# A change to a kernel

A Trainium2 kernel in Tile for eight cores. Each change is traced through the code before it is run; then its result is given, and at the end why.

## The inputs

From the reference program:

~~~python
kernel_name = 'mk_conv_preact_d2_conv_nchw512_d85425'
~~~

The reference program's inputs, by name, type and shape, before any split over the cores:

~~~text
x: bfloat16 [16, 512, 64, 64]
L0_conv_K_w: bfloat16 [49, 512]
L0_conv_K_b: bfloat16 [49]
L0_conv_conv0_w: bfloat16 [512, 512]
L0_conv_conv0_b: bfloat16 [512]
L0_conv_ln_w: bfloat16 [512, 7, 7]
L0_conv_ln_b: bfloat16 [512, 7, 7]
L0_conv_conv1_w: bfloat16 [512, 512]
L0_conv_conv1_b: bfloat16 [512]
L1_conv_weights1: bfloat16 [64, 64, 64, 64]
L1_conv_weights2: bfloat16 [64, 64, 64, 64]
~~~

## The kernel

This version passes the check below. Parts that the changes do not touch are left out, as marked.

~~~python
import numpy as np
import ml_dtypes
import concourse.tile as tile
import concourse.bass as bass
from concourse import mybir
from concourse.libnrt import PhysicalAddress, get_dma_mask_from_physical, logical_to_physical_core_id
BF = mybir.dt.bfloat16
F32 = mybir.dt.float32
ALU = mybir.AluOpType
ACTF = mybir.ActivationFunctionType
AX = mybir.AxisListType
NB = 2
def input_shard_spec():
    return {"x": (("core_a", "core_b", "hbm"), None, None, None)}
def ch64(blk, u):
    if blk == 0:
        return 448 * u
    return 64 + 128 * (blk - 1) + 64 * u
def kx_list():
    out = []
    for r in range(8):
        out += [4 * r + 1 + j for j in range(4)]
        out += [(64 - ((4 * r + 4) & 31)) & 63] + [61 - 4 * r + j for j in range(3)]
    assert sorted(out) == list(range(64))
    return np.array(out)
def dft_tables():
    w = np.arange(64)
    u = np.arange(32)
    th = 2 * np.pi * np.outer(w, u) / 64
    c, s = np.cos(th), np.sin(th)
    alt = np.cos(np.pi * w)
    BD = np.zeros((2, 64, 2, 2, 32))
    for h in range(2):
        BD[h, :, h, 0] = c
        BD[h, :, h, 1] = -s
# ... lines 36 to 41 stand in the diff
    M2[0, 1, :, :, 0] = S
    M2[0, 0, :, :, 1] = -S
    M2[0, 1, :, :, 1] = C
    M2[1, 0, :, :, 0] = C
# ... lines 46 to 56 stand in the diff
        M4[h, 1, :, h] = -2 * s.T
        M4[h, 0, 0, h] = 1
        M4[h, 1, 0, h] = alt
    M4 *= 0.5 / 4096
    tabs = [BD.reshape(128, 128)] + [M2[i].reshape(128, 128) for i in range(3)]
    tabs += [M3.reshape(128, 128), M4.reshape(128, 128) * 64.0, np.eye(128)]
    return np.stack(tabs, axis=1).reshape(128, -1).astype(ml_dtypes.bfloat16)
# ... lines 64 to 86 stand in the diff
    of = outs[0].rearrange("b c h w -> b c (h w)")
    ctab = nc.inline_tensor(dft_tables(), name="ctab")
    ftab = nc.inline_tensor(f32_tables(), name="ftab")
    phis = np.zeros((8, 128, 1), np.float32)
    phis[7] = 1
    ptab = nc.inline_tensor(phis, name="ptab")
    from contextlib import ExitStack
    with ExitStack() as st:
# ... lines 95 to 101 stand in the diff
        mp = E(tc.psum_pool(name="mp", bufs=4))
# ... lines 103 to 108 stand in the diff
                if k == 0:
                    for u in range(2):
# ... lines 111 to 144 stand in the diff
        for i, nm in enumerate(("L0_conv_ln_w", "L0_conv_ln_b")):
            src = ins[nm].rearrange("c i j -> c (i j)")
            for u in range(2):
                nc.scalar.dma_start(out=lnp[64 * u:64 * u + 64, i, 0, :], in_=src[448 * u:448 * u + 64, :])
# ... lines 149 to 158 stand in the diff
                t = sp.tile([ap2.shape[0], 2, 64], BF, name="cols")
                nc.vector.tensor_copy(t[:], ap2.rearrange("p (a c) -> p a c", c=64)[:, 0:8:7, :])
                return t[:].rearrange("p a b -> p (a b)")
            return ap2[:, ch64(blk, 0):ch64(blk, 0) + 128]
        pb = bank(BF, 1024)
# ... lines 164 to 214 stand in the diff
                for j in range(8):
                    nc.vector.bn_stats(bs[:, j, :], xt[b][:, k, j * 512:(j + 1) * 512])
                mv = sp.tile([128, 2], F32, name="mv")
# ... lines 218 to 243 stand in the diff
                for k in range(4):
                    for hf in range(2):
                        nc.tensor.matmul(pk[64 * hf:64 * hf + 64, :], lhsT=kws[:, k, :], rhs=xt[b][:, k, (2 * j + hf) * 512:(2 * j + hf + 1) * 512], start=(k == 0), stop=(k == 3))
                nc.scalar.copy(ky[:, j, :], pk[:])
# ... lines 248 to 254 stand in the diff
            nc.tensor.matmul(pq[:, 0:1], lhsT=PSW, rhs=mneg[:], start=True, stop=True)
            al = sp.tile([128, 4], F32, name="al")
            nc.vector.tensor_tensor(out=al[:, 0:1], in0=pq[:, 0:1], in1=mneg[:], op=ALU.min)
            nc.vector.tensor_tensor(out=al[:, 1:2], in0=al[:, 0:1], in1=mneg[:], op=ALU.subtract)
            nc.scalar.activation(al[:, 2:3], al[:, 1:2], ACTF.Exp)
            nc.vector.tensor_tensor(out=al[:, 3:4], in0=al[:, 2:3], in1=zz[:], op=ALU.mult)
            pq2 = bank()
            nc.tensor.matmul(pq2[:, 0:1], lhsT=PSW, rhs=al[:, 3:4], start=True, stop=True)
            zt = sp.tile([128, 1], F32, name="zt")
            nc.vector.tensor_tensor(out=zt[:], in0=pq2[:, 0:1], in1=al[:, 3:4], op=ALU.add)
            nc.vector.reciprocal(zt[:], zt[:])
# ... lines 266 to 278 stand in the diff
                pb = bank(BF, 1024)
                for hf in range(2):
# ... lines 281 to 307 stand in the diff
            nc.vector.bn_stats(b6[:], f0[:])
            m2 = sp.tile([128, 2], F32, name="m2")
            nc.vector.bn_aggr(m2[:], b6[:])
            nc.vector.scalar_tensor_tensor(out=m2[:, 1:2], in0=m2[:, 0:1], scalar=m2[:, 0:1], in1=m2[:, 1:2], op0=ALU.mult, op1=ALU.add)
            pl = bank()
            nc.tensor.matmul(pl[:, 0:2], lhsT=ONE, rhs=m2[:], start=True, stop=True)
            ls = sp.tile([128, 4], F32, name="ls")
            nc.vector.tensor_copy(ls[:, 0:2], pl[:, 0:2])
            nc.vector.tensor_tensor(out=ls[:, 2:3], in0=ls[:, 0:1], in1=ls[:, 0:1], op=ALU.mult)
            nc.vector.tensor_tensor(out=ls[:, 2:3], in0=ls[:, 1:2], in1=ls[:, 2:3], op=ALU.subtract)
            nc.scalar.activation(ls[:, 3:4], ls[:, 2:3], ACTF.Sqrt, bias=eps[:, 0:1])
            nc.vector.reciprocal(ls[:, 3:4], ls[:, 3:4])
            nc.vector.tensor_scalar(out=f0[:], in0=f0[:], scalar1=ls[:, 0:1], scalar2=ls[:, 3:4], op0=ALU.subtract, op1=ALU.mult)
            nc.vector.tensor_tensor(out=f0[:], in0=f0[:], in1=lnp[:, 0, :, :].rearrange("p a b -> p (a b)"), op=ALU.mult)
            nc.vector.tensor_tensor(out=f0[:], in0=f0[:], in1=lnp[:, 1, :, :].rearrange("p a b -> p (a b)"), op=ALU.add)
# ... lines 323 to 418 stand in the diff
                for j in range(8):
                    nc.tensor.transpose(pb[:, j * 128:j * 128 + 128], Zs[:, jp * 8 + j, :], ID)
                zT = rp.tile([128, 8, 128], BF, name="zT", tag="T2", bufs=4, offset=83968)
                nc.vector.tensor_copy(zT[:].rearrange("p a b -> p (a b)"), pb[:])
                for jj in range(2):
                    px = bank()
                    for j in range(4):
                        uu = jp * 8 + jj * 4 + j
                        nc.tensor.matmul(px[:, j * 128:(j + 1) * 128], lhsT=zT[:, jj * 4 + j, :], rhs=M2[1 if uu == 0 else 0], start=True, stop=True)
                    src = px[:].rearrange("p (k rs ri) -> p rs k ri", k=4, ri=2)
                    k0 = jp * 8 + jj * 4
                    if jj % 2:
                        nc.scalar.copy(Xv[:, :, k0:k0 + 4, b, :], src)
                    else:
                        nc.vector.tensor_copy(Xv[:, :, k0:k0 + 4, b, :], src)
# ... lines 434 to 437 left out
        def spectral(Xr, Ys):
            Xv = Xr[:].rearrange("p r (f b) -> p r f b", b=4)
            Yv = Ys[:].rearrange("p r (f b) -> p f r b", b=4)
            Wv = Ws[:].rearrange("p s k o -> p (s k) o")
            for f0 in range(0, 264, 16):
                nf = min(16, 264 - f0)
                pa = [bank() for _ in range(2)]
                for f in range(nf):
                    for s in range(2):
                        ps_ = slice(64 * s, 64 * s + 64)
                        nc.tensor.matmul(pa[s][ps_, f * 32:f * 32 + 32], lhsT=Wv[ps_, f0 + f, :], rhs=Xv[ps_, :, f0 + f, :], start=True, stop=True)
                for s in range(2):
                    ps_ = slice(64 * s, 64 * s + 64)
                    src = pa[s][ps_, 0:nf * 32].rearrange("p (f r b) -> p f r b", r=8, b=4)
                    if s:
                        nc.scalar.mul(Yv[ps_, f0:f0 + nf, :, :], src, 1.0 / 64)
                    else:
                        nc.vector.tensor_scalar(out=Yv[ps_, f0:f0 + nf, :, :], in0=src, scalar1=1.0 / 64, scalar2=None, op0=ALU.mult)
        def inv(b, Yr):
# ... lines 457 to 460 left out
            Vs = rp.tile([128, 64, 2, 32], BF, name="Vs", tag="big0", offset=67584)
            Vw = Vs[:].rearrange("p h ri u -> p u ri h")
            for jp in range(4):
                pb = bank(BF, 1024)
# ... lines 465 to 468 left out
                if jp == 0:
                    pb2 = bank(BF, 1024)
                    nc.tensor.transpose(pb2[:, 0:128], Yv[:, 32, :], ID)
                    yN = sp.tile([128, 128], BF, name="yN")
                    nc.vector.tensor_copy(yN[:], pb2[:, 0:128])
                for jj in range(2):
                    pv = bank()
                    for j in range(4):
                        uu = jp * 8 + jj * 4 + j
                        if uu == 0:
                            nc.tensor.matmul(pv[:, 0:64], lhsT=yT[:, 0, :], rhs=M3[:, 0:64], start=True, stop=True)
                            nc.tensor.matmul(pv[:, 64:128], lhsT=yN[:], rhs=M3[:, 0:64], start=True, stop=True)
                        else:
                            nc.tensor.matmul(pv[:, j * 128:(j + 1) * 128], lhsT=yT[:, jj * 4 + j, :], rhs=M3, start=True, stop=True)
                    src = pv[:].rearrange("p (k ri h) -> p k ri h", k=4, ri=2)
                    k0 = jp * 8 + jj * 4
                    if jj % 2:
# ... lines 486 to 555 stand in the diff
~~~

## The check

Each version is built for the chip and then run in the instruction-level simulator with its race detector on. The run must end, and the outputs must be finite and agree with the reference within bounds. A version can fail by a data race, a semaphore race, a deadlock, NaN or inf, wrong values, a read of memory that it has not written, or a refusal by the build. The simulator fills memory that was never written with NaN and refuses most reads of bytes that still belong to an earlier tile. Tile gives a tile its slot at its first write; tiles of one tag take their slots in the order in which the code first writes them, while other ready work may be reordered; a deadlock over slots is found when the kernel is built. The race detector takes semaphore waits and drains, with what follows from them, as order. Queue order serves between TensorE's matmuls and transposes, except in the row-tile case below; on another engine it does not order a compute instruction's write after an earlier compute instruction's read, whatever the distance. It also counts as data races, when nothing orders them, two engines on one PSUM bank and 32-partition quadrant, reads included; two matmuls from different row tiles of one tiling mode into one bank and quadrant; and two Pool instructions in which different Q7 cores both read or both write the same 16 partitions, the cores being counted from each operand's start partition. A wait on an engine's compute instruction covers its earlier compute instructions. Most reads of SBUF or PSUM bytes last written under another tensor's name are refused, padding included.

## Change 1, to the kernel above

~~~diff
--- before.py
+++ after.py
@@ -36,6 +36,7 @@
         BD[h, :, h, 1, 0] = alt
     kx = kx_list()
     ph = 2 * np.pi * np.outer(np.arange(64), kx) / 64
+    perm = np.array([8 * (i % 8) + i // 8 for i in range(64)])
     M2 = np.zeros((3, 2, 64, 64, 2))
     C, S = np.cos(ph), np.sin(ph)
     M2[0, 0, :, :, 0] = C
@@ -46,11 +47,13 @@
     M2[1, 0, :, :, 1] = -S
     M2[2, 1, :, :, 0] = C
     M2[2, 1, :, :, 1] = -S
+    M2 = M2[:, :, perm]
     M3 = np.zeros((64, 2, 2, 64))
     M3[:, 0, 0] = C.T
     M3[:, 1, 0] = -S.T
     M3[:, 0, 1] = S.T
     M3[:, 1, 1] = C.T
+    M3 = M3[..., perm]
     M4 = np.zeros((2, 2, 32, 2, 64))
     for h in range(2):
         M4[h, 0, :, h] = 2 * c.T
@@ -64,23 +67,15 @@
 def f32_tables():
     p = np.arange(128)
     G = (p[:, None] // 16 == p[None, :] // 16) / 16.0
-    H = ((p[:, None] % 32) // 16 == (p[None, :] % 32) // 16) / 64.0
     P = (p[:, None] == (p[None, :] + 64) % 128) * 1.0
     ONE = np.ones((128, 128)) / 128.0
-    mk = np.zeros((128, 4))
-    mk[:, 0] = (p // 32) % 2 == 0
-    mk[:, 1] = (p // 32) % 2 == 1
+    G8 = (p[:, None] // 16 == np.arange(8)[None]) * 8.0
+    MK = (p[:, None] % 4 == np.arange(4)[None]) * 1.0
     SEL = np.zeros((128, 49))
     for o in range(49):
         SEL[o, o] = 1
         SEL[64 + o, o] = 1
-    Gs = [G]
-    for u in range(2):
-        c = np.arange(64 * u, 64 * u + 64).reshape(2, 1, 32)
-        Gs.append(G[:, np.broadcast_to(c, (2, 2, 32)).reshape(-1)])
-    for i in range(4):
-        Gs.append(G[:, np.tile(np.arange(32 * i, 32 * i + 32), 4)])
-    return np.concatenate([H, P, ONE, mk, SEL] + Gs, axis=1).astype(np.float32)
+    return np.concatenate([G, P, ONE, G8, MK, SEL], axis=1).astype(np.float32)
 def kernel(tc, ins, outs):
     nc = tc.nc
     xf = ins["x"].rearrange("b c h w -> b c (h w)")
@@ -95,7 +90,7 @@
         E = st.enter_context
         cp = E(tc.sbuf_pool(name="consts", bufs=1))
         xp = E(tc.sbuf_pool(name="xp", bufs=1))
-        up = E(tc.sbuf_pool(name="up", bufs=2))
+        up = E(tc.sbuf_pool(name="up", bufs=1))
         sp = E(tc.sbuf_pool(name="small", bufs=2))
         rp = E(tc.sbuf_pool(name="rp", bufs=1))
         cvp = E(tc.psum_pool(name="cv", bufs=4))
@@ -103,6 +98,19 @@
         dp = E(tc.tile_pool(name="stg", bufs=1, space=bass.MemoryType.DRAM))
         def bank(dt=F32, n=512):
             return mp.tile([128, n], dt, name="mb", tag="mb")
+        pid = nc.sync.partition_id()
+        xcd = [[dp.tile([128, 72, 64], BF, name=f"xc{b}{k}") for k in range(4)] for b in range(NB)]
+        frd = [[dp.tile([128, 16, 56], BF, name=f"fr{b}{k}") for k in range(4)] for b in range(NB)]
+        stg = [dp.tile([8, 128, 4096], BF, name=f"s{i}") for i in range(8)]
+        ub = [up.tile([128, 8, 8, 64], BF, name=f"U{i}") for i in range(2)]
+        db = [up.tile([128, 8, 56], BF, name=f"Dc{i}") for i in range(2)]
+        zer = cp.tile([128, 4, 64], BF, name="zer")
+        nc.vector.memset(zer[:], 0.0)
+        def pads():
+            for b in range(NB):
+                for k in range(4):
+                    for r0 in (0, 68):
+                        nc.sync.dma_start(out=xcd[b][k][:, r0:r0 + 4, :], in_=zer[:])
         xt = [xp.tile([128, 4, 4096], BF, name=f"x{b}") for b in range(NB)]
         def load_x(b):
             for k in range(4):
@@ -111,34 +119,29 @@
                         nc.sync.dma_start(out=xt[b][64 * u:64 * u + 64, 0, :], in_=xf[b, ch64(0, u):ch64(0, u) + 64, :])
                 else:
                     nc.sync.dma_start(out=xt[b][:, k, :], in_=xf[b, ch64(k, 0):ch64(k, 0) + 128, :])
+        load_x(0)
         tab = cp.tile([128, 7, 128], BF, name="tab")
         nc.scalar.dma_start(out=tab[:], in_=ctab[:].rearrange("p (a b) -> p a b", b=128))
-        ft = cp.tile([128, 10 * 128 + 4 + 49], F32, name="ft")
+        ft = cp.tile([128, 3 * 128 + 8 + 4 + 49], F32, name="ft")
         nc.scalar.dma_start(out=ft[:], in_=ftab[:])
-        load_x(0)
         BD, M2, M3, M4, ID = tab[:, 0, :], [tab[:, 1 + i, :] for i in range(3)], tab[:, 4, :], tab[:, 5, :], tab[:, 6, :]
-        H, PSW, ONE = [ft[:, i * 128:(i + 1) * 128] for i in range(3)]
-        mkE, mkO = ft[:, 384:385], ft[:, 385:386]
-        SEL = ft[:, 388:437]
-        GV = [ft[:, 437 + i * 128:437 + (i + 1) * 128] for i in range(7)]
-        kwn = rp.tile([64, 512], BF, name="kwn", offset=58368)
+        G, PSW, ONE = [ft[:, i * 128:(i + 1) * 128] for i in range(3)]
+        G8, MK, SEL = ft[:, 384:392], ft[:, 392:396], ft[:, 396:445]
+        kwn = rp.tile([64, 512], BF, name="kwn", offset=75776)
         nc.vector.memset(kwn[:], 0.0)
         nc.scalar.dma_start(out=kwn[0:49, :], in_=ins["L0_conv_K_w"][:, :])
-        wn = [rp.tile([128, 4, 512], BF, name=f"wn{i}", offset=50176 + 4096 * i) for i in range(2)]
+        wn = [rp.tile([128, 4, 512], BF, name=f"wn{i}", offset=67584 + 4096 * i) for i in range(2)]
         for i, nm in enumerate(("L0_conv_conv0_w", "L0_conv_conv1_w")):
             for u in range(2):
                 nc.scalar.dma_start(out=wn[i][64 * u:64 * u + 64, 0, :], in_=ins[nm][448 * u:448 * u + 64, :])
             nc.scalar.dma_start(out=wn[i][:, 1:4, :], in_=ins[nm][64:448, :].rearrange("(k p) c -> p k c", p=128))
-        brow0 = rp.tile([1, 2, 512], BF, name="brow0", offset=59392)
+        brow0 = rp.tile([1, 2, 512], BF, name="brow0", offset=76800)
         for i, nm in enumerate(("L0_conv_conv0_b", "L0_conv_conv1_b")):
             nc.scalar.dma_start(out=brow0[:, i, :], in_=ins[nm].rearrange("(a c) -> a c", a=1))
-        brow = cp.tile([1, 512], BF, name="brow")
-        nc.vector.tensor_copy(brow[:, 0:128].rearrange("p (a c) -> p a c", c=64), brow0[:, 0, :].rearrange("p (a c) -> p a c", c=64)[:, 0:8:7, :])
-        nc.vector.tensor_copy(brow[:, 128:512], brow0[:, 0, 64:448])
-        brow1 = cp.tile([1, 8, 2, 2, 32], BF, name="brow1")
-        for j in range(8):
-            c0 = ch64(j // 2, j % 2)
-            nc.vector.tensor_copy(brow1[:, j, :, :, :], brow0[:, 1, c0:c0 + 64].rearrange("p (a c) -> p a c", a=2).unsqueeze(2).broadcast_to([1, 2, 2, 32]))
+        brow = cp.tile([1, 2, 512], BF, name="brow")
+        for i in range(2):
+            nc.vector.tensor_copy(brow[:, i, 0:128].rearrange("p (a c) -> p a c", c=64), brow0[:, i, :].rearrange("p (a c) -> p a c", c=64)[:, 0:8:7, :])
+            nc.vector.tensor_copy(brow[:, i, 128:512], brow0[:, i, 64:448])
         ones = cp.tile([1, 64], BF, name="ones")
         nc.vector.memset(ones[:], 1.0)
         lnp = cp.tile([128, 2, 4, 49], BF, name="lnp")
@@ -149,10 +152,6 @@
             nc.scalar.dma_start(out=lnp[:, i, 1:4, :], in_=src[64:448, :].rearrange("(k p) f -> p k f", p=128))
         eps = cp.tile([128, 1], F32, name="eps")
         nc.vector.memset(eps[:], 1e-5)
-        I32 = cp.tile([128, 32], BF, name="I32")
-        for q in range(4):
-            nc.vector.tensor_copy(I32[32 * q:32 * q + 32, :], ID[32 * q:32 * q + 32, 32 * q:32 * q + 32])
-        load_x(1)
         kwT = cp.tile([128, 4, 64], BF, name="kwT")
         def cols(ap2, blk):
             if blk == 0:
@@ -164,51 +163,42 @@
         for k in range(4):
             nc.tensor.transpose(pb[:, k * 64:k * 64 + 64], cols(kwn[:], k), ID[0:64, 0:64])
         nc.vector.tensor_copy(kwT[:].rearrange("p a b -> p (a b)"), pb[:, 0:256])
-        wT0 = rp.tile([128, 4, 512], BF, name="wT0", offset=79872)
-        wT1 = rp.tile([128, 4, 8, 2, 2, 32], BF, name="wT1", offset=83968)
+        wT = [rp.tile([128, 4, 512], BF, name=f"wT{i}", offset=83968 + 4096 * i) for i in range(2)]
         for i in range(2):
             for k in range(4):
                 pb = bank(BF, 1024)
                 for ob in range(4):
                     nc.tensor.transpose(pb[:, ob * 128:ob * 128 + 128], cols(wn[i][:, ob, :], k), ID)
-                if i == 0:
-                    nc.vector.tensor_copy(wT0[:, k, :], pb[:, 0:512])
-                else:
-                    pv = pb[:, 0:512].rearrange("p (j c) -> p j c", c=32)
-                    wv = wT1[:, k].rearrange("p j a d c -> p (j a) d c")
-                    for d in range(2):
-                        nc.vector.tensor_copy(wv[:, :, d, :], pv)
-        pid = nc.sync.partition_id()
+                nc.vector.tensor_copy(wT[i][:, k, :], pb[:, 0:512])
         phi = cp.tile([128, 1], F32, name="phi")
         nc.sync.dma_start(out=phi[:], in_=ptab[bass.ds(pid, 1), :, :].rearrange("a p c -> (a p) c"))
         Ws = rp.tile([128, 8, 33, 64], BF, name="Ws", offset=0)
         row4 = nc.sync.snap((64 - ((pid * 4 + 4) % 32)) % 64, min_val=0, max_val=60)
         OC = 8
-        def spectral_weights():
-            for oc in range(64 // OC):
-                raw = rp.tile([128, OC, 8, 64], BF, name="raw", tag="raw", bufs=2, offset=33792)
-                for s in range(2):
-                    src = ins[f"L1_conv_weights{s + 1}"]
-                    ps_ = slice(64 * s, 64 * s + 64)
-                    os_ = slice(oc * OC, oc * OC + OC)
-                    nc.sync.dma_start(out=raw[ps_, :, 0:4, :], in_=src[:, os_, bass.ds(pid * 4 + 1, 4), :])
-                    nc.sync.dma_start(out=raw[ps_, :, 4:5, :], in_=src[:, os_, bass.ds(row4, 1), :])
-                    nc.sync.dma_start(out=raw[ps_, :, 5:8, :], in_=src[:, os_, bass.ds(61 - pid * 4, 3), :])
-                g = nc.gpsimd
-                df = sp.tile([128, OC, 64], F32, name="df", bufs=1)
-                p3 = sp.tile([128, OC, 64], BF, name="p3", bufs=1)
-                p4 = sp.tile([128, OC, 64], BF, name="p4", bufs=1)
-                g.tensor_tensor(out=df[:], in0=raw[:, :, 3, :], in1=raw[:, :, 4, :], op=ALU.subtract)
-                g.tensor_scalar(out=df[:], in0=df[:], scalar1=phi[:, 0:1], scalar2=None, op0=ALU.mult)
-                g.tensor_tensor(out=p3[:], in0=raw[:, :, 4, :], in1=df[:], op=ALU.add)
-                g.tensor_tensor(out=p4[:], in0=raw[:, :, 3, :], in1=df[:], op=ALU.subtract)
-                for s in range(8):
-                    part = p3[:] if s == 3 else p4[:] if s == 4 else raw[:, :, 7 - s, :]
-                    ov = Ws[:, s, :, oc * OC:(oc + 1) * OC].rearrange("p k o -> p o k")
-                    g.tensor_tensor(out=ov[:, :, 1:33], in0=raw[:, :, s, 1:33], in1=part[:, :, 63:31:-1], op=ALU.add)
-                    g.tensor_tensor(out=ov[:, :, 0:1], in0=raw[:, :, s, 0:1], in1=part[:, :, 0:1], op=ALU.add)
+        def spectral_weights(oc, g):
+            raw = rp.tile([128, OC, 8, 64], BF, name="raw", tag="raw", bufs=2, offset=50688)
+            for s in range(2):
+                src = ins[f"L1_conv_weights{s + 1}"]
+                ps_ = slice(64 * s, 64 * s + 64)
+                os_ = slice(oc * OC, oc * OC + OC)
+                nc.sync.dma_start(out=raw[ps_, :, 0:4, :], in_=src[:, os_, bass.ds(pid * 4 + 1, 4), :])
+                nc.sync.dma_start(out=raw[ps_, :, 4:5, :], in_=src[:, os_, bass.ds(row4, 1), :])
+                nc.sync.dma_start(out=raw[ps_, :, 5:8, :], in_=src[:, os_, bass.ds(61 - pid * 4, 3), :])
+            df = sp.tile([128, OC, 64], F32, name="df", bufs=1)
+            p3 = sp.tile([128, OC, 64], BF, name="p3", bufs=1)
+            p4 = sp.tile([128, OC, 64], BF, name="p4", bufs=1)
+            g.tensor_tensor(out=df[:], in0=raw[:, :, 3, :], in1=raw[:, :, 4, :], op=ALU.subtract)
+            g.tensor_scalar(out=df[:], in0=df[:], scalar1=phi[:, 0:1], scalar2=None, op0=ALU.mult)
+            g.tensor_tensor(out=p3[:], in0=raw[:, :, 4, :], in1=df[:], op=ALU.add)
+            g.tensor_tensor(out=p4[:], in0=raw[:, :, 3, :], in1=df[:], op=ALU.subtract)
+            for s in range(8):
+                part = p3[:] if s == 3 else p4[:] if s == 4 else raw[:, :, 7 - s, :]
+                ov = Ws[:, s, :, oc * OC:(oc + 1) * OC].rearrange("p k o -> p o k")
+                g.tensor_tensor(out=ov[:, :, 1:33], in0=raw[:, :, s, 1:33], in1=part[:, :, 63:31:-1], op=ALU.add)
+                g.tensor_tensor(out=ov[:, :, 0:1], in0=raw[:, :, s, 0:1], in1=part[:, :, 0:1], op=ALU.add)
         info = []
-        def prelude(b):
+        pre = {}
+        def prelude_a(b):
             stc = sp.tile([128, 4, 2], F32, name="stc")
             for k in range(4):
                 bs = sp.tile([128, 8, 6], F32, name="bs")
@@ -218,26 +208,24 @@
                 nc.vector.bn_aggr(mv[:], bs[:].rearrange("p a b -> p (a b)"))
                 nc.vector.tensor_copy(stc[:, k, 0:1], mv[:, 0:1])
                 nc.vector.scalar_tensor_tensor(out=stc[:, k, 1:2], in0=mv[:, 0:1], scalar=mv[:, 0:1], in1=mv[:, 1:2], op0=ALU.mult, op1=ALU.add)
+            st8 = sp.tile([128, 4, 8], F32, name="st8")
+            nc.vector.tensor_tensor(out=st8[:], in0=stc[:, :, 0:1].broadcast_to([128, 4, 8]), in1=G8.unsqueeze(1).broadcast_to([128, 4, 8]), op=ALU.mult)
             pm = bank()
-            pv = pm[:, 0:56].rearrange("p (k v t) -> p k v t", k=4, v=7)
-            for k in range(4):
-                rhs = stc[:, k, :]
-                for v in range(7):
-                    nc.tensor.matmul(pv[:, k, v, :], lhsT=GV[v], rhs=rhs, start=True, stop=True)
-            ms = sp.tile([128, 28, 2], F32, name="ms")
-            nc.vector.tensor_copy(ms[:].rearrange("p a b -> p (a b)"), pm[:, 0:56])
-            sc = sp.tile([128, 28], F32, name="sc")
+            nc.tensor.matmul(pm[:, 0:8], lhsT=G, rhs=stc[:].rearrange("p k t -> p (k t)"), start=True, stop=True)
+            nc.tensor.matmul(pm[:, 8:40], lhsT=ONE, rhs=st8[:].rearrange("p k t -> p (k t)"), start=True, stop=True)
+            ms = sp.tile([128, 4, 2], F32, name="ms")
+            nc.vector.tensor_copy(ms[:].rearrange("p a b -> p (a b)"), pm[:, 0:8])
+            m8 = sp.tile([128, 4, 8], F32, name="m8")
+            nc.vector.tensor_copy(m8[:].rearrange("p a b -> p (a b)"), pm[:, 8:40])
+            sc = sp.tile([128, 4], F32, name="sc")
             nc.vector.tensor_tensor(out=sc[:], in0=ms[:, :, 0], in1=ms[:, :, 0], op=ALU.mult)
             nc.vector.tensor_tensor(out=sc[:], in0=ms[:, :, 1], in1=sc[:], op=ALU.subtract)
             nc.scalar.activation(sc[:], sc[:], ACTF.Sqrt, bias=eps[:, 0:1])
             nc.vector.reciprocal(sc[:], sc[:])
-            msv = ms[:].rearrange("p (k v) t -> p k v t", k=4)
-            scv = sc[:].rearrange("p (k v) -> p k v", k=4)
             kws = sp.tile([128, 4, 64], BF, name="kws")
             for k in range(4):
-                nc.vector.tensor_scalar(out=xt[b][:, k, :], in0=xt[b][:, k, :], scalar1=msv[:, k, 0, 0:1], scalar2=None, op0=ALU.subtract)
-                nc.vector.tensor_scalar(out=kws[:, k, :], in0=kwT[:, k, :], scalar1=scv[:, k, 0:1], scalar2=None, op0=ALU.mult)
-            ky = rp.tile([128, 4, 512], F32, name="ky", tag="ky", offset=50176)
+                nc.vector.tensor_scalar(out=kws[:, k, :], in0=kwT[:, k, :], scalar1=sc[:, k:k + 1], scalar2=None, op0=ALU.mult)
+            ky = rp.tile([128, 4, 512], F32, name="ky", tag="ky", offset=33792)
             mx4 = sp.tile([128, 4], F32, name="mx4")
             for j in range(4):
                 pk = bank()
@@ -248,7 +236,7 @@
                 nc.vector.reduce_max(out=mx4[:, j:j + 1], in_=pk[:], axis=AX.X)
             mneg = sp.tile([128, 1], F32, name="mneg")
             nc.vector.reduce_max(out=mneg[:], in_=mx4[:], axis=AX.X, negate=True)
-            ex = rp.tile([128, 4, 512], BF, name="ex", tag="ex", offset=58368)
+            ex = rp.tile([128, 4, 512], BF, name="ex", tag="ex", offset=41984)
             zz = sp.tile([128, 1], F32, name="zz")
             nc.scalar.activation(ex[:].rearrange("p a b -> p (a b)"), ky[:].rearrange("p a b -> p (a b)"), ACTF.Exp, bias=mneg[:, 0:1], accum_out=zz[:, 0:1])
             pq = bank()
@@ -266,13 +254,16 @@
             nc.vector.tensor_tensor(out=zt[:], in0=zt[:], in1=al[:, 2:3], op=ALU.mult)
             wsel = sp.tile([128, 49], BF, name="wsel")
             nc.vector.tensor_scalar(out=wsel[:], in0=SEL, scalar1=zt[:, 0:1], scalar2=None, op0=ALU.mult)
-            eT = rp.tile([128, 16, 128], BF, name="eT", tag="eT", offset=62464)
+            eT = rp.tile([128, 16, 128], BF, name="eT", tag="eT", offset=46080)
             exf = ex[:].rearrange("p a b -> p (a b)")
             for j in range(2):
                 pb = bank(BF, 1024)
                 for t in range(8):
                     nc.tensor.transpose(pb[:, t * 128:t * 128 + 128], exf[:, (j * 8 + t) * 128:(j * 8 + t + 1) * 128], ID)
                 nc.scalar.copy(eT[:, j * 8:j * 8 + 8, :].rearrange("p a b -> p (a b)"), pb[:])
+            pre[b] = (eT, wsel, ms, sc, m8)
+        def prelude_b(b):
+            eT, wsel, ms, sc, m8 = pre[b]
             pF = bank()
             for t in range(16):
                 jj, jb = divmod(t, 4)
@@ -281,27 +272,30 @@
                     n0 = (2 * jj + hf) * 512 + jb * 128
                     for k in range(4):
                         nc.tensor.transpose(pb[:, hf * 512 + k * 128:hf * 512 + k * 128 + 128], xt[b][:, k, n0:n0 + 128], ID)
-                xT = rp.tile([128, 1024], BF, name="xT", tag="xT", bufs=6, offset=66560)
+                xT = rp.tile([128, 1024], BF, name="xT", tag="xT", bufs=5, offset=67584)
                 if t % 2:
                     nc.scalar.copy(xT[:], pb[:])
                 else:
                     nc.vector.tensor_copy(xT[:], pb[:])
                 for hf in range(2):
                     nc.tensor.matmul(pF[64 * hf:64 * hf + 64, :], lhsT=eT[:, t, 64 * hf:64 * hf + 64], rhs=xT[:, hf * 512:hf * 512 + 512], start=(t == 0), stop=(t == 15))
-            Fs = rp.tile([128, 512], BF, name="Fs", tag="Fs", offset=78848)
+            for k in range(4):
+                nc.vector.tensor_scalar(out=xt[b][:, k, :], in0=xt[b][:, k, :], scalar1=ms[:, k, 0:1], scalar2=None, op0=ALU.subtract)
+                nc.sync.dma_start(out=xcd[b][k][:, 4:68, :], in_=xt[b][:, k, :].rearrange("p (h w) -> p h w", w=64))
+            Fs = rp.tile([128, 512], BF, name="Fs", tag="Fs", offset=77824)
             nc.vector.tensor_copy(Fs[:], pF[:])
             pf = bank()
             for k in range(4):
                 nc.tensor.matmul(pf[:, k * 49:k * 49 + 49], lhsT=Fs[:, k * 128:k * 128 + 128], rhs=wsel[:], start=True, stop=True)
             fx = sp.tile([128, 4, 49], BF, name="fx")
             for k in range(4):
-                nc.vector.tensor_scalar(out=fx[:, k, :], in0=pf[:, k * 49:k * 49 + 49], scalar1=scv[:, k, 0:1], scalar2=None, op0=ALU.mult)
+                nc.vector.tensor_scalar(out=fx[:, k, :], in0=pf[:, k * 49:k * 49 + 49], scalar1=ms[:, k, 0:1], scalar2=sc[:, k:k + 1], op0=ALU.subtract, op1=ALU.mult)
             p0 = bank()
             for ob in range(4):
                 o0 = slice(ob * 49, ob * 49 + 49)
                 for k in range(4):
-                    nc.tensor.matmul(p0[:, o0], lhsT=wT0[:, k, ob * 128:ob * 128 + 128], rhs=fx[:, k, :], start=(k == 0), stop=False)
-                nc.tensor.matmul(p0[:, o0], lhsT=brow[:, ob * 128:ob * 128 + 128], rhs=ones[:, 0:49], start=False, stop=True)
+                    nc.tensor.matmul(p0[:, o0], lhsT=wT[0][:, k, ob * 128:ob * 128 + 128], rhs=fx[:, k, :], start=(k == 0), stop=False)
+                nc.tensor.matmul(p0[:, o0], lhsT=brow[:, 0, ob * 128:ob * 128 + 128], rhs=ones[:, 0:49], start=False, stop=True)
             f0 = sp.tile([128, 196], F32, name="f0")
             nc.vector.tensor_copy(f0[:], p0[:, 0:196])
             b6 = sp.tile([128, 6], F32, name="b6")
@@ -323,96 +317,110 @@
             f1 = sp.tile([128, 4, 49], BF, name="f1")
             nc.vector.tensor_scalar(out=f1[:].rearrange("p a b -> p (a b)"), in0=f0[:], scalar1=0.0, scalar2=None, op0=ALU.max)
             p1 = bank()
-            for j in range(8):
-                k0 = slice(j * 49, j * 49 + 49)
+            for ob in range(4):
+                o0 = slice(ob * 49, ob * 49 + 49)
                 for k in range(4):
-                    nc.tensor.matmul(p1[:, k0], lhsT=wT1[:, k, j].rearrange("p a d c -> p (a d c)"), rhs=f1[:, k, :], start=(k == 0), stop=False)
-                nc.tensor.matmul(p1[:, k0], lhsT=brow1[:, j].rearrange("p a d c -> p (a d c)"), rhs=ones[:, 0:49], start=False, stop=True)
-            fw = sp.tile([128, 8, 7, 7], F32, name="fw", bufs=1)
-            for j in range(8):
-                nc.vector.tensor_scalar(out=fw[:, j, :, :].rearrange("p a b -> p (a b)"), in0=p1[:, j * 49:j * 49 + 49], scalar1=scv[:, j // 2, 1 + j % 2:2 + j % 2], scalar2=None, op0=ALU.mult)
-            nc.vector.tensor_scalar(out=fw[:, :, 3, 3], in0=fw[:, :, 3, 3], scalar1=1.0, scalar2=None, op0=ALU.add)
-            fs = sp.tile([128, 8, 4, 7], BF, name="fs")
-            nc.vector.tensor_scalar(out=fs[:], in0=fw[:, :, 0:7:2, :], scalar1=mkE, scalar2=None, op0=ALU.mult)
-            for j in range(8):
-                nc.vector.scalar_tensor_tensor(out=fs[:, j, 0:3, :], in0=fw[:, j, 1:6:2, :], scalar=mkO, in1=fs[:, j, 0:3, :], op0=ALU.mult, op1=ALU.add)
-            info.append(dict(ms=msv, fs=fs))
-        ubufs = {}
-        def conv(b, blk):
-            inf = info[b]
-            for u in range(2):
-                U = up.tile([128, 70, 64], BF, name="U", tag="U")
-                nc.vector.memset(U[:, 0:3, :], 0.0)
-                nc.vector.memset(U[:, 66:70, :], 0.0)
+                    nc.tensor.matmul(p1[:, o0], lhsT=wT[1][:, k, ob * 128:ob * 128 + 128], rhs=f1[:, k, :], start=(k == 0), stop=False)
+                nc.tensor.matmul(p1[:, o0], lhsT=brow[:, 1, ob * 128:ob * 128 + 128], rhs=ones[:, 0:49], start=False, stop=True)
+            fr = sp.tile([128, 4, 7, 23], BF, name="fr")
+            nc.vector.memset(fr[:], 0.0)
+            for k in range(4):
+                nc.vector.tensor_scalar(out=fr[:, k, :, 14:7:-1], in0=p1[:, k * 49:k * 49 + 49].rearrange("p (i j) -> p j i", i=7), scalar1=sc[:, k:k + 1], scalar2=None, op0=ALU.mult)
+            nc.vector.tensor_scalar(out=fr[:, :, 3, 11], in0=fr[:, :, 3, 11], scalar1=1.0, scalar2=None, op0=ALU.add)
+            fxe = rp.tile([128, 4, 16, 56], BF, name="fxe", tag="fxe", offset=41984)
+            frv = fr[:].rearrange("p k j t -> p k j t")
+            for e in range(16):
+                nc.vector.tensor_copy(fxe[:, :, e, :].rearrange("p k (j r) -> p k j r", r=8), frv[:, :, :, 15 - e:23 - e])
+            for k in range(4):
+                nc.sync.dma_start(out=frd[b][k][:], in_=fxe[:, k, :, :])
+            info.append(m8)
+        units = []
+        nld = [0]
+        def arms():
+            for arm in tc.SwitchCoreId([mybir.EngineType.Pool], n=128):
+                yield arm
+        def load(cc):
+            if nld[0] >= len(units):
+                return
+            n = nld[0]
+            nld[0] += 1
+            b, blk, hb = units[n]
+            U, Dc = ub[n % 2], db[n % 2]
+            xa = xcd[b][blk][:]
+            xv = bass.AP(xa.tensor, xa.offset + hb * 32 * 4608, [[64 * 4608, 2], [64, 16], [4608, 4], [4 * 4608, 8], [512, 8], [1, 64]])
+            fv = frd[b][blk][:].rearrange("(rt h j g) e f -> rt h e g j f", rt=2, h=2, j=8)[:, hb]
+            for arm in arms():
+                m = get_dma_mask_from_physical(arm.pa.phys, arm.pa.phys)
+                cc.remote_dma_fused([bass.RemoteDMATransfer(dma_engine_mask=m, pieces=[
+                    ([bass.Src(xv)], [bass.Dst(U[:].rearrange("p a b c -> p (a b c)"))]),
+                    ([bass.Src(fv)], [bass.Dst(Dc[:].rearrange("p a b -> p (a b)"))])])])
+        def conv_unit(n):
+            b, blk, hb = units[n]
+            m8 = info[b]
+            U, Dc = ub[n % 2], db[n % 2]
+            D = up.tile([128, 56, 4, 8], BF, name="D", tag="D", bufs=2)
+            for g in range(4):
+                nc.vector.tensor_scalar(out=D[:, :, g, :], in0=Dc[:].rearrange("p a (b c) -> p (a b) c", c=8), scalar1=MK[:, g:g + 1], scalar2=None, op0=ALU.mult)
+            for j2 in range(2):
+                jj = 2 * hb + j2
+                ps = [cvp.tile([128, 512], F32, name="cv", tag="cv") for _ in range(2)]
+                for n_, dj in enumerate((3, 0, 1, 2, 4, 5, 6)):
+                    c0, c1 = max(0, 3 - dj), min(64, 67 - dj)
+                    for ct in range(4):
+                        jl = 4 * j2 + ct
+                        for rt in range(2):
+                            pv = ps[rt][32 * ct:32 * ct + 32, :].rearrange("p (r w) -> p r w", w=64)
+                            nc.tensor.matmul(pv[:, :, c0:c1], lhsT=D[64 * rt:64 * rt + 64, jl * 7 + dj, :, :].rearrange("p a b -> p (a b)"),
+                                             rhs=U[64 * rt:64 * rt + 64, jl, :, c0 + dj - 3:c1 + dj - 3], start=(n_ == 0), stop=(n_ == 6))
                 for rt in range(2):
-                    g = 2 * u + rt
-                    src = xt[b][32 * g:32 * g + 32, blk, :].rearrange("p (h w) -> p h w", w=64)
-                    nc.vector.tensor_copy(U[64 * rt:64 * rt + 32, 3:67, :], src)
-                    nc.vector.tensor_copy(U[64 * rt + 32:64 * rt + 64, 2:66, :], src)
-                    nc.vector.memset(U[64 * rt + 32:64 * rt + 64, 66:67, :], 0.0)
-                ubufs[b, blk, u] = U
-            for u in range(2):
-                U = ubufs[b, blk, u]
-                D = up.tile([128, 28, 32], BF, name="D", tag="D")
-                fsv = inf["fs"][:, 2 * blk + u, :, :].rearrange("p a b -> p (a b)")
-                nc.vector.tensor_tensor(out=D[:], in0=fsv.unsqueeze(2).broadcast_to([128, 28, 32]), in1=I32[:].unsqueeze(1).broadcast_to([128, 28, 32]), op=ALU.mult)
-                for t in range(2):
-                    ps = [cvp.tile([128, 512], F32, name="cv", tag="cv") for _ in range(2)]
-                    taps = [(1, 3)] + [(p, dj) for p in range(4) for dj in range(7) if (p, dj) != (1, 3)]
-                    for n, (p, dj) in enumerate(taps):
-                        for q in range(4):
-                            h0 = 16 * q + 8 * t
-                            c0, c1 = max(0, 3 - dj), min(64, 67 - dj)
-                            for rt in range(2):
-                                pv = ps[rt][32 * q:32 * q + 32, :].rearrange("p (r w) -> p r w", w=64)
-                                nc.tensor.matmul(pv[:, :, c0:c1], lhsT=D[64 * rt:64 * rt + 64, p * 7 + dj, :],
-                                                 rhs=U[64 * rt:64 * rt + 64, h0 + 2 * p:h0 + 2 * p + 8, c0 + dj - 3:c1 + dj - 3],
-                                                 start=(n == 0), stop=(n == 27))
-                    for rt in range(2):
-                        i = 2 * u + rt
-                        dst = xt[b][:, blk, i * 1024 + t * 512:i * 1024 + t * 512 + 512]
-                        nc.scalar.activation(dst, ps[rt][:], ACTF.Identity, bias=inf["ms"][:, blk, 3 + i, 0:1])
+                    a = 4 * rt + jj
+                    nc.scalar.activation(xt[b][:, blk, a * 512:a * 512 + 512], ps[rt][:], ACTF.Identity, bias=m8[:, blk, a:a + 1])
         def fwd(b, Xs):
-            x2 = xt[b][:, 0, :].rearrange("p (i n) -> p i n", i=4)
-            xn = rp.tile([128, 4, 1024], BF, name="xn", tag="big0", offset=67584)
-            st4 = sp.tile([128, 4, 2], F32, name="st4")
-            for i in range(4):
-                bs = sp.tile([128, 2, 6], F32, name="bs2")
-                for j in range(2):
-                    nc.vector.bn_stats(bs[:, j, :], x2[:, i, j * 512:(j + 1) * 512])
-                nc.vector.bn_aggr(st4[:, i, :], bs[:].rearrange("p a b -> p (a b)"))
-                nc.vector.scalar_tensor_tensor(out=st4[:, i, 1:2], in0=st4[:, i, 0:1], scalar=st4[:, i, 0:1], in1=st4[:, i, 1:2], op0=ALU.mult, op1=ALU.add)
+            x2 = xt[b][:, 0, :].rearrange("p (a n) -> p a n", a=8)
+            xn = rp.tile([128, 8, 512], BF, name="xn", tag="big0", offset=67584)
+            st8 = sp.tile([128, 8, 2], F32, name="st82")
+            bs = sp.tile([128, 8, 6], F32, name="bs2")
+            for a in range(8):
+                nc.vector.bn_stats(bs[:, a, :], x2[:, a, :])
+            for a in range(8):
+                nc.vector.bn_aggr(st8[:, a, :], bs[:, a, :])
+            sq = sp.tile([128, 8], F32, name="sq")
+            nc.vector.tensor_tensor(out=sq[:], in0=st8[:, :, 0], in1=st8[:, :, 0], op=ALU.mult)
+            nc.vector.tensor_tensor(out=st8[:, :, 1], in0=st8[:, :, 1], in1=sq[:], op=ALU.add)
             pm = bank()
-            nc.tensor.matmul(pm[:, 0:8], lhsT=H, rhs=st4[:].rearrange("p a b -> p (a b)"), start=True, stop=True)
-            ms = sp.tile([128, 4, 2], F32, name="ms2")
-            nc.vector.tensor_copy(ms[:].rearrange("p a b -> p (a b)"), pm[:, 0:8])
-            sc = sp.tile([128, 4], F32, name="sc2")
+            nc.tensor.matmul(pm[:, 0:16], lhsT=ONE, rhs=st8[:].rearrange("p a b -> p (a b)"), start=True, stop=True)
+            ms = sp.tile([128, 8, 2], F32, name="ms2")
+            nc.vector.tensor_copy(ms[:].rearrange("p a b -> p (a b)"), pm[:, 0:16])
+            sc = sp.tile([128, 8], F32, name="sc2")
             nc.vector.tensor_tensor(out=sc[:], in0=ms[:, :, 0], in1=ms[:, :, 0], op=ALU.mult)
             nc.vector.tensor_tensor(out=sc[:], in0=ms[:, :, 1], in1=sc[:], op=ALU.subtract)
             nc.scalar.activation(sc[:], sc[:], ACTF.Sqrt, bias=eps[:, 0:1])
             nc.vector.reciprocal(sc[:], sc[:])
-            for i in range(4):
-                nc.vector.tensor_scalar(out=xn[:, i, :], in0=x2[:, i, :], scalar1=ms[:, i, 0:1], scalar2=sc[:, i:i + 1], op0=ALU.subtract, op1=ALU.mult)
+            for a in range(8):
+                nc.vector.tensor_scalar(out=xn[:, a, :], in0=x2[:, a, :], scalar1=ms[:, a, 0:1], scalar2=sc[:, a:a + 1], op0=ALU.subtract, op1=ALU.mult)
             Zs = rp.tile([128, 32, 128], BF, name="Zs", tag="big1", offset=75776)
             Zw = Zs[:].rearrange("p u (ri h) -> p h ri u", ri=2)
-            for jp in range(4):
-                pb = bank(BF, 1024)
-                for j2 in range(2):
-                    pv = pb[:, j2 * 512:(j2 + 1) * 512].rearrange("p (q i c) -> p q i c", q=4, i=4)
-                    for i in range(4):
-                        nc.tensor.transpose(pv[:, :, i, :], xn[:, i, (2 * jp + j2) * 128:(2 * jp + j2 + 1) * 128], ID)
-                xT = rp.tile([128, 2, 4, 128], BF, name="xT2", tag="T2", bufs=4, offset=83968)
-                nc.vector.tensor_copy(xT[:].rearrange("p a b c -> p (a b c)"), pb[:])
-                for q in range(4):
-                    pz = bank()
-                    for j2 in range(2):
-                        nc.tensor.matmul(pz[:, j2 * 128:(j2 + 1) * 128], lhsT=xT[:, j2, q, :], rhs=BD, start=True, stop=True)
-                    h0 = 16 * q + 4 * jp
-                    src = pz[:, 0:256].rearrange("p (h ri u) -> p h ri u", h=4, ri=2)
-                    if q % 2:
-                        nc.scalar.copy(Zw[:, h0:h0 + 4, :, :], src)
-                    else:
-                        nc.vector.tensor_copy(Zw[:, h0:h0 + 4, :, :], src)
+            xTs = []
+            for kp in range(4):
+                pb = bank(BF, 1024)
+                for a in range(8):
+                    nc.tensor.transpose(pb[:, a * 128:a * 128 + 128], xn[:, a, kp * 128:kp * 128 + 128], ID)
+                xT = rp.tile([128, 8, 128], BF, name="xT2", tag="T2", bufs=4, offset=83968)
+                src = pb[:].rearrange("p (c r) -> p r c", r=8)
+                if kp % 2:
+                    nc.scalar.copy(xT[:], src)
+                else:
+                    nc.vector.tensor_copy(xT[:], src)
+                xTs.append(xT)
+            for ro in range(8):
+                pz = bank()
+                for kp in range(4):
+                    nc.tensor.matmul(pz[:, kp * 128:kp * 128 + 128], lhsT=xTs[kp][:, ro, :], rhs=BD, start=True, stop=True)
+                src = pz[:].rearrange("p (k ri u) -> p k ri u", k=8, ri=2)
+                if ro % 2:
+                    nc.scalar.copy(Zw[:, ro * 8:ro * 8 + 8, :, :], src)
+                else:
+                    nc.vector.tensor_copy(Zw[:, ro * 8:ro * 8 + 8, :, :], src)
             Xv = Xs[:].rearrange("p rs (k b ri) -> p rs k b ri", k=33, b=2)
             for jp in range(4):
                 pb = bank(BF, 1024)
@@ -486,70 +494,104 @@
                         nc.scalar.copy(Vw[:, k0:k0 + 4, :, :], src)
                     else:
                         nc.vector.tensor_copy(Vw[:, k0:k0 + 4, :, :], src)
-            Vf = Vs[:].rearrange("p (q j h2) ri u -> p q j (h2 ri u)", q=4, j=8)
-            for jp in range(2):
-                vts = []
-                for q in range(4):
-                    pb = bank(BF, 1024)
-                    for j in range(4):
-                        nc.tensor.transpose(pb[:, j * 128:j * 128 + 128], Vf[:, q, jp * 4 + j, :], ID)
-                    vT = rp.tile([128, 4, 128], BF, name="vT", tag="T3", bufs=4, offset=75776)
-                    nc.scalar.copy(vT[:].rearrange("p a b -> p (a b)"), pb[:, 0:512])
-                    vts.append(vT)
-                for i in range(4):
-                    py = bank()
-                    for j in range(4):
-                        for q in range(4):
-                            nc.tensor.matmul(py[32 * q:32 * q + 32, j * 128:(j + 1) * 128], lhsT=vts[q][:, j, 32 * i:32 * i + 32], rhs=M4, start=True, stop=True)
-                    dst = xt[b][:, 0, i * 1024 + jp * 512:i * 1024 + jp * 512 + 512]
-                    nc.vector.tensor_tensor(out=dst, in0=py[:], in1=dst, op=ALU.add)
-        def out_view(bb, blk, i):
-            c0 = ch64(blk, i // 2) + 32 * (i % 2)
-            return of[bb, c0:c0 + 32, :].rearrange("c (q n) -> q c n", q=4)
-        prelude(0)
-        prelude(1)
-        spectral_weights()
-        conv(0, 0)
-        conv(1, 0)
+            vts = []
+            for kp in range(4):
+                pb = bank(BF, 1024)
+                for ro in range(8):
+                    h0 = ro * 8 + 2 * kp
+                    nc.tensor.transpose(pb[:, ro * 128:ro * 128 + 128], Vs[:, h0:h0 + 2, :, :].rearrange("p a b c -> p (a b c)"), ID)
+                vT = rp.tile([128, 128, 8], BF, name="vT", tag="T2", bufs=4, offset=83968)
+                src = pb[:].rearrange("p (r c) -> p c r", r=8)
+                if kp % 2:
+                    nc.scalar.copy(vT[:], src)
+                else:
+                    nc.vector.tensor_copy(vT[:], src)
+                vts.append(vT)
+            for a in range(8):
+                py = bank()
+                for kp in range(4):
+                    nc.tensor.matmul(py[:, kp * 128:kp * 128 + 128], lhsT=vts[kp][:, 16 * a:16 * a + 16, :].rearrange("p a b -> p (a b)"), rhs=M4, start=True, stop=True)
+                dst = xt[b][:, 0, a * 512:a * 512 + 512]
+                nc.vector.tensor_tensor(out=dst, in0=py[:], in1=dst, op=ALU.add)
+        sent = []
+        def send(cc, b, blk):
+            n = len(sent)
+            sent.append((b, blk))
+            s, sem = stg[n], cc.sems[8 + n]
+            for arm in arms():
+                r = arm.logical % 8
+                pd = logical_to_physical_core_id((arm.logical - r) % 128, arm.node_id_4, trn_type="TRN2")
+                pa = PhysicalAddress.from_phys(pd)
+                dst = s[r].rearrange("(a p) (k q w) -> p q a k w", p=16, q=8, w=64)
+                cc.remote_dma(dst, xt[b][:, blk, :], remote_sem=sem, pid=pa.pnc, routing_id=pa.rid,
+                              dma_engine_mask=get_dma_mask_from_physical(arm.pa.phys, pd))
+                if r == 0:
+                    cc.wait_inc(sem, 4 * 16 + 4 * 8, acquire=[s[:]])
+        def drain(n):
+            b, blk = sent[n]
+            with tc.If(pid == 0):
+                for r in range(8):
+                    for u in range(4):
+                        c0 = ch64(blk, u // 2) + 32 * (u % 2)
+                        nc.sync.dma_start(out=of[2 * r + b, c0:c0 + 32, :], in_=stg[n][r, 32 * u:32 * u + 32, :])
+        order = [(0, 1), (0, 0), (1, 0), (0, 2), (0, 3), (1, 1), (1, 2), (1, 3)]
+        for b, blk in order:
+            units += [(b, blk, 0), (b, blk, 1)]
+        grp = [list(range(8))]
+        ncv = [0]
+        def conv(cc, snd=True):
+            for _ in range(2):
+                conv_unit(ncv[0])
+                ncv[0] += 1
+                load(cc)
+            if snd:
+                send(cc, *order[ncv[0] // 2 - 1])
         Xs = rp.tile([128, 64, 132], BF, name="Xs", offset=33792)
         Xr = rp.tile([128, 8, 1056], BF, name="Xr", offset=50688)
-        fwd(0, Xs)
-        fwd(1, Xs)
-        grp = [list(range(8))]
-        with tc.collective(replica_groups=grp, shared_outs=[Xr[:]], sems=1) as cc:
-            inc = cc.remote_dma_broadcast_einops(Xr[:], Xs[:].rearrange("p (r s) f -> p r (s f)", r=8), remote_sem=cc.sems[0], rearrange="R p S f -> S p R f")
-            cc.wait_inc(cc.sems[0], inc, acquire=[Xr[:]])
-        conv(0, 1)
-        Ys = rp.tile([128, 8, 1056], BF, name="Ys", offset=33792)
-        spectral(Xr, Ys)
+        spectral_weights(0, nc.gpsimd)
+        spectral_weights(1, nc.gpsimd)
+        load_x(1)
+        pads()
+        spectral_weights(2, nc.gpsimd)
+        spectral_weights(3, nc.gpsimd)
+        prelude_a(0)
+        prelude_b(0)
+        prelude_a(1)
+        with tc.collective(replica_groups=grp, shared_outs=[Xr[:]] + [s[:] for s in stg[:3]], sems=20) as cc:
+            load(cc)
+            load(cc)
+            prelude_b(1)
+            conv(cc)
+            spectral_weights(4, nc.vector)
+            spectral_weights(5, nc.vector)
+            conv(cc, False)
+            fwd(0, Xs)
+            spectral_weights(6, nc.vector)
+            spectral_weights(7, nc.vector)
+            conv(cc, False)
+            fwd(1, Xs)
+            inc = cc.remote_dma_broadcast_einops(Xr[:], Xs[:].rearrange("p (r s) f -> p r (s f)", r=8), remote_sem=cc.sems[19], rearrange="R p S f -> S p R f")
+            cc.wait_inc(cc.sems[19], inc, acquire=[Xr[:]])
+            drain(0)
+            conv(cc)
+            conv(cc)
+            drain(1)
+            Ys = rp.tile([128, 8, 1056], BF, name="Ys", offset=33792)
+            spectral(Xr, Ys)
+        drain(2)
         Yr = rp.tile([128, 8, 1056], BF, name="Yr", offset=0)
-        order = [(0, 1), (0, 2), (0, 3), (1, 1), (1, 2), (1, 3), (0, 0), (1, 0)]
-        stg = [dp.tile([7, 128, 4096], BF, name=f"s{i}") for i in range(8)]
-        with tc.collective(replica_groups=grp, shared_outs=[Yr[:]] + [s[:] for s in stg], sems=9) as cc:
-            inc = cc.remote_dma_broadcast_einops(Yr[:], Ys[:], remote_sem=cc.sems[8], rearrange="R p S f -> S p R f")
-            cc.wait_inc(cc.sems[8], inc, acquire=[Yr[:]])
-            conv(0, 2)
-            conv(0, 3)
+        with tc.collective(replica_groups=grp, shared_outs=[Yr[:]] + [s[:] for s in stg[3:]], sems=20) as cc:
+            inc = cc.remote_dma_broadcast_einops(Yr[:], Ys[:], remote_sem=cc.sems[19], rearrange="R p S f -> S p R f")
+            cc.wait_inc(cc.sems[19], inc, acquire=[Yr[:]])
+            conv(cc)
+            drain(3)
             inv(0, Yr)
+            send(cc, 0, 0)
+            conv(cc)
+            drain(4)
             inv(1, Yr)
-            for k in range(1, 4):
-                conv(1, k)
-            for n, (b, blk) in enumerate(order):
-                s, sem = stg[n], cc.sems[n]
-                for arm in tc.SwitchCoreId([mybir.EngineType.Pool], n=512):
-                    r = arm.logical % 8
-                    if r == 0:
-                        cc.wait_entry_barrier(synchronizes=[s[:]])
-                        cc.wait_inc(sem, 3 * 16 + 4 * 8, acquire=[s[:]])
-                        continue
-                    pd = logical_to_physical_core_id((arm.logical - r) % 128, arm.node_id_4, trn_type="TRN2")
-                    pa = PhysicalAddress.from_phys(pd)
-                    cc.remote_dma(s[r - 1], xt[b][:, blk, :], remote_sem=sem, pid=pa.pnc, routing_id=pa.rid,
-                                  dma_engine_mask=get_dma_mask_from_physical(arm.pa.phys, pd))
-        with tc.If(pid == 0):
-            for n, (b, blk) in enumerate(order):
-                for i in range(4):
-                    nc.sync.dma_start(out=out_view(b, blk, i), in_=xt[b][:, blk, i * 1024:(i + 1) * 1024])
-                for r in range(1, 8):
-                    for i in range(4):
-                        nc.sync.dma_start(out=out_view(2 * r + b, blk, i), in_=stg[n][r - 1, :, i * 1024:(i + 1) * 1024])
+            send(cc, 1, 0)
+            drain(5)
+            drain(6)
+            conv(cc)
+        drain(7)
~~~

### Trace

1. Hunks in order.
   - Tables: `perm` reorders M2 axis 2 and the last axis of M3. The f32 table becomes G, P, ONE, G8, MK, SEL.
   - Pools: `up` goes to bufs=1. New DRAM tiles xcd, frd; new SBUF tiles ub, db, zer.
   - Setup: rp offsets move, `wT0` and `wT1` become the list `wT`, brow holds both biases.
   - `spectral_weights(oc, g)`: raw moves to 50688.
   - The prelude is split in a and b. Centring moves after the attention sum, and filters go to frd.
   - Conv becomes self-DMA loads plus 7 matmul taps.
   - fwd and inv get the (c, row mod 8) layout. send, drain and the main order are rewritten, with 20 semaphores per collective.

2. Table offsets. G, P and ONE fill 0..383, G8 384..391, MK 392..395, SEL 396..444. `ft` is 3·128+8+4+49 = 445 wide. The slices agree.

3. Does dropping the early centring change the attention? A key row changes by a constant over pixels, and softmax removes it. `fx` uses `scalar1=ms[:, k, 0:1]`, subtract, then multiply by sc. wsel carries the normaliser, so the weights sum to one. Equal results.

4. Means for conv. st8 = mean·8 where p//16 equals the column. ONE (1/128) sums 16 such terms: 8/128 = 1/16. m8[:, blk, a] is the mean of channels 16a..16a+15 on every partition. Correct.

5. Filter skew. `fr[:, k, :, 14:7:-1]` puts tap i at 14−i. `fxe[e]` takes 15−e..22−e, so i = e−r−1. At e=0 the slice ends at 23, the width. At e=15 it is 0..7. Positions outside 8..14 are zero from the memset. The centre i=3 is index 11, as in the added 1.0. Padding is 4 rows, so output row 8r+ro at tap i reads padded row 8r+ro+i+1 = 8r+e. Agrees.

6. Load. xv has steps 64·4608 (rt), 64 (e), 4608 (g), 4·4608 (j), 512 (r). The largest row is 15+56 = 71 of 72. Partition is 64rt+4e+g, matching `MK` by p%4. The free size is 8·8·64 = 4096, as U. fv has 2·16·4 partitions and 8·56 = 448 elements, as Dc. Rows 0..3 and 68..71 are written by pads, 4..67 by prelude_b. Every byte has a writer.

7. Load order. units[0] and [1] are batch 0, whose xcd and frd are written in prelude_b(0). Unit 4, batch 1, is loaded after conv_unit(2), past prelude_b(1). Unit n+2 reuses ub[n%2] after conv_unit(n) has read it. Units 10 and 11 load in the first collective and are used in the second. The load counter stops at 16.

8. Conv matmuls. M = 4·8 = 32, placed at 32ct; N = 512, one bank. rt 0 uses ps[0] and rt 1 uses ps[1], so no two row tiles share a bank. The first tap dj=3 covers all columns and carries start. Each quadrant has one group of 7. The Trainium skill's PSUM page makes zero regions per bank and quadrant, so the four ct groups do not clear each other. Partition 32ct+8g+ro of column block a=4rt+2hb+j2 holds channel 16a+4ct+g, row 8r+ro.

9. fwd. pb column a·128+8c16+ro is regrouped to xT[ro, c]. pz for ro places r=2kp+h at Zs index 8ro+r, whose true row is 8r+ro. perm[i] = 8(i%8)+i//8 gives the same. M2 axis 2 is that row index, because C is (row, kx). Four T2 slots hold four live xT tiles, and all are released before the first zT needs its slot. ONE averages 16 channels times 8 rows, one group.

10. inv. Vs index 8ro+2kp+h2 is transposed, vT is [c, ro], and `16 * a:16 * a + 16` gives M=128 in the layout of dst. M3's last axis has the same perm. The vT tile is 2048 bytes, as zT. The left-out yT lines decide nothing that is printed here.

11. send and drain. The destination view "p q a k w" takes partition 8p+q, then a, k, w: channel 16a+p, row 8k+q. This is the layout of step 8. Core 0 now sends to itself, so one 16 is added: 4·16+4·8. Sends are n=0..2 in the first collective, stg[:3], and 3..7 in the second, stg[3:]. Semaphores are 8..15, with 19 for each collective's broadcast; no sharing within a collective. Each drain(n) follows send n.

12. rp regions. ky is 33792..41984, ex to 46080, eT to 50176. fxe is 41984..49152, after ex and eT of its batch are read; ex of batch 1 comes after fxe(0). xT is 5·2048 to 77824, Fs to 78848, over wn, kwn and brow0, which were read earlier. wT at 83968..92160 is last read in prelude_b(1), before fwd's T2.

13. Space. rp 92160, xp 65536, up 16384+1792+7168 = 25344: 183040 bytes. The up growth is 3840, while ft shrinks by 3552 and I32 and brow1 go. Growth is small.

14. Xr at 50688..67584 is named in `shared_outs=[Xr[:]] + ...` on entry, yet raw for oc 4..7 is written at 50688..67072 inside the same collective. Does the entry take Xr's slot? If it did, raw(4) would wait for Xr's release at spectral, which needs Ws from raw(4..7): a cycle. But a tile takes its slot at its first write, and Xr's first write is the broadcast, emitted after spectral_weights(7) and fwd(1). Could a peer's broadcast land before this core's raw is read? That turns on when readiness for Xr is signalled to peers; the collective's code is not printed. The earlier text shows `wait_entry_barrier(synchronizes=[s[:]])`, a wait tied to a named buffer. A printed line that signals Xr early does not exist, so neither failure follows.

15. Engines. spectral_weights on VectorE reads SBUF operands that all start at partition 0, so no quadrant mismatch arises under the rule on the Trainium skill's VectorE page. GpSimd touches no PSUM. PSUM uses 4+4 banks.

16. Weighing. All index maps, counts and first writers agree. The riskiest new access is raw over Xr inside the collective, resting on Xr's first write at the broadcast. If that fails, a build-time deadlock is the likely form. The forecast is a pass with that doubt.

Verdict before the run: it passes the check (chance of passing: 60 in 100).

### Result

The version deadlocked.

~~~text
concourse.bass_interp.DeadlockException: Deadlock detected!
Tile Yr_5875 (needed by I-5876, InstRemoteDMABroadcastHostgenTriggerAnt from kernel.py::583) is waiting for a slot of tag 'offset=0 bytes=16896 bufs=1 align_bytes=32' of pool 'rp' (bufs=1); live tiles on the bytes of that tag's free slots: Ws_267.
Tile raw_2281 (needed by I-2282, InstDMACopy from kernel.py::184) is waiting for a slot of tag 'raw' (without tag= or offset=, a tile's tag is its name) of pool 'rp' (bufs=2); live tiles on the bytes of that tag's free slots: Xr_269.
If tiles on the same bytes must be live at the same time, give one of them other bytes, for example with offset= or a larger ring window.
Core 0, ins I-2283, InstDMACopy from kernel.py::185 deadlocked waiting for instruction I-2282, InstDMACopy from kernel.py::184 to start in instruction I-2283
Core 0, ins I-2284, InstDMACopy from kernel.py::186 deadlocked waiting for instruction I-2283, InstDMACopy from kernel.py::185 to start in instruction I-2284
Core 0, ins I-2285, InstDMACopy from kernel.py::184 deadlocked waiting for instruction I-2284, InstDMACopy from kernel.py::186 to start in instruction I-2285
Core 0, ins I-2286, InstDMACopy from kernel.py::185 deadlocked waiting for instruction I-2285, InstDMACopy from kernel.py::184 to start in instruction I-2286
Core 0, ins I-2287, InstDMACopy from kernel.py::186 deadlocked waiting for instruction I-2286, InstDMACopy from kernel.py::185 to start in instruction I-2287
Core 0, ins I-2291, InstTensorTensor from kernel.py::190 deadlocked waiting for instruction I-2283, InstDMACopy from kernel.py::185 to complete in instruction I-2291
Core 0, ins I-2291, InstTensorTensor from kernel.py::190 deadlocked waiting for instruction I-2285, InstDMACopy from kernel.py::184 to complete in instruction I-2291
Core 0, ins I-2291, InstTensorTensor from kernel.py::190 deadlocked waiting for instruction I-2282, InstDMACopy from kernel.py::184 to complete in instruction I-2291
[cut]
~~~

## Trying a fix

Step 14 names this cycle, then wrongly dismisses it: raw_2281 (I-2282) waits for Xr_269, already live before its broadcast; Yr_5875's wait for Ws_267 follows from it. The fault is raw's `offset=50688`; bytes 67584..83968 are free whenever raw runs. The core list is cut.

~~~diff
--- before.py
+++ after.py
@@ -177,5 +177,5 @@
         OC = 8
         def spectral_weights(oc, g):
-            raw = rp.tile([128, OC, 8, 64], BF, name="raw", tag="raw", bufs=2, offset=50688)
+            raw = rp.tile([128, OC, 8, 64], BF, name="raw", tag="raw", bufs=2, offset=67584)
             for s in range(2):
                 src = ins[f"L1_conv_weights{s + 1}"]
~~~

Two raw slots of 8192 bytes end at 83968, clear of Xr, Xs and T2. In program order they follow wn, kwn and brow0, precede xT and Fs, and later alternate with xn and Zs of fwd, so every wait points backwards. The pool total stays 92160. The doubt lies in what the deadlock hid: the sends' count of 96, the self-loads, and the left-out yT lines of inv. Chance of passing: 72 in 100.

The patched version was refused by the build.

~~~text
[INTERNAL_ERROR] [NCC_INLA001] Unhandled exception with message: === BIR verification failed ===
Reason: Argument access pattern must be between 2-D and 5-D.
Instruction: I-1052
Opcode: RemoteDMAHostgenTriggerAnt
Instruction Source: (RemoteDMAHostgenTriggerAnt: I-1052)Source Kernel "test_kernel:timed_kernel"File "kernel.py",line 354
~~~

### A second try, on top of the first

The first fault, the slot cycle of raw and Xr, is gone: the new message names no slot. A second fault that it hid now shows. The build refuses I-1052, a RemoteDMAHostgenTriggerAnt, for an access pattern outside 2-D to 5-D. The instruction is likely from `cc.remote_dma_fused` in `load`. There `xv` lists six pairs, counts 2, 16, 4, 8, 8 and 64, for rt, e, g, j, r and w. No neighbouring pairs merge: steps 294912, 64, 4608, 18432, 512 and 1 never equal the next step times its count. Change 1 added this line; step 6 checked its reach, not its rank. `fv` keeps five dims, and so does the destination view in `send`. A repair must cut one dim: rt, the outermost, splits U into partitions 0..63 and 64..127, so two 5-D pieces carry the same bytes.

~~~diff
--- before.py
+++ after.py
@@ -348,10 +348,11 @@
             U, Dc = ub[n % 2], db[n % 2]
             xa = xcd[b][blk][:]
-            xv = bass.AP(xa.tensor, xa.offset + hb * 32 * 4608, [[64 * 4608, 2], [64, 16], [4608, 4], [4 * 4608, 8], [512, 8], [1, 64]])
+            xv = [bass.AP(xa.tensor, xa.offset + (2 * rt + hb) * 32 * 4608, [[64, 16], [4608, 4], [4 * 4608, 8], [512, 8], [1, 64]]) for rt in range(2)]
             fv = frd[b][blk][:].rearrange("(rt h j g) e f -> rt h e g j f", rt=2, h=2, j=8)[:, hb]
             for arm in arms():
                 m = get_dma_mask_from_physical(arm.pa.phys, arm.pa.phys)
                 cc.remote_dma_fused([bass.RemoteDMATransfer(dma_engine_mask=m, pieces=[
-                    ([bass.Src(xv)], [bass.Dst(U[:].rearrange("p a b c -> p (a b c)"))]),
+                    ([bass.Src(xv[0])], [bass.Dst(U[0:64, :, :, :].rearrange("p a b c -> p (a b c)"))]),
+                    ([bass.Src(xv[1])], [bass.Dst(U[64:128, :, :, :].rearrange("p a b c -> p (a b c)"))]),
                     ([bass.Src(fv)], [bass.Dst(Dc[:].rearrange("p a b -> p (a b)"))])])])
         def conv_unit(n):
~~~

Each source now has 16·4·8·8·64 = 262144 elements, equal to 64 partitions of 4096 in U, and starts at channel 64rt + 32hb, so the data are unchanged and the rank is five. The new risk is a transfer of three pieces where two stood. Values, races and the count of 96 in `send` have not yet been shown by a completed run, and a left-out line may still hide a fault. Chance of passing: 66 in 100.

The patched version passed the check.

The run confirms that both faults are gone; nothing was run on a chip. The patch cures the cycle and the pattern's rank and keeps the single first collective. It gives up freedom for `raw`: its loads for oc 6 and 7 must wait for `xn` and `Zs` of `fwd(0, Xs)`. "free whenever `raw` runs" is too wide: `wn`, `kwn`, `brow0`, `xT`, `Fs`, `xn`, `Zs` and `Vs` use those bytes in turn, before or after it, and its loads may have to wait for those before. Likewise "precede `xT` and `Fs`" holds only for oc 0 to 3: the loads for oc 4 and 5 come after the `xT` and `Fs` tiles of `prelude_b(1)`.

## Why change 1 failed

The deciding rule is that a tile named in `shared_outs` is held from the collective's entry, not from its broadcast. It is read from the first message: kernel.py::583, counted in the diff, is the `with tc.collective(` line that names `Yr[:]`, one line above the broadcast. So the first collective's entry takes the bytes of `Xr` as well, before the calls for oc 4 to 7. `Xr` is let go only after `spectral(Xr, Ys)`, which needs the `Ws` that those calls complete.

The second fault has its own rule, given by the build: an access pattern of the remote DMA has two to five dims. Line 354, counted the same way, is the `cc.remote_dma_fused` line, and `xv` had six.

On a chip. The build stops while the instructions are being ordered, so no program exists and nothing reaches a chip.

The trace in hindsight. Step 14 went wrong. It found the overlap and wrote out the very cycle, then closed it with "a tile takes its slot at its first write, and Xr's first write is the broadcast". It assumed without checking that opening the collective does not count as taking `Xr`, and added that "A printed line that signals Xr early does not exist". The `shared_outs=[Xr[:]]` line is that line: entry is where the buffer is offered to the peers, so it has to be owned by then.

The removed lines gave the comparison. There `with tc.collective(replica_groups=grp, shared_outs=[Xr[:]], sems=1)` opened only after `spectral_weights()` and both `fwd` calls. The change reversed that order. It also moved `raw` from offset 33792, where its two slots ended at 50176 and were clear of `Xr`, to 50688; the cycle needs both, and the patched version takes away the second.

Step 6 listed the steps of `xv`, the largest row and the sizes, but did not count the dims against a limit. The unit and send counts of steps 7 and 11 hold on recount.

To carry over. When a collective is opened earlier so that work moves inside it, treat each tile in `shared_outs` as holding its bytes from entry. Then check that no tile first written inside uses those bytes while the shared tile's last reader depends on that work. For a hand-built access pattern, count its dims as well as its reach.
